# A change to a kernel

A Trainium2 kernel in Tile. Each change is traced through the code before it is run; then its result is given, and at the end why.

## The inputs

From the reference program:

~~~python
kernel_name = 'mk_conv_preact_d2_conv_nchw768_32eb48'
~~~

The reference program's inputs, by name, type and shape:

~~~text
x: float32 [2, 768, 64, 64]
L0_conv_in_proj_w: float32 [1536, 768]
L0_conv_conv_w: float32 [1536, 1, 3, 3]
L0_conv_conv_b: float32 [1536]
L0_conv_x_proj_w: float32 [56, 1536]
L0_conv_dt_w: float32 [1, 1536, 48]
L0_conv_dt_b: float32 [1, 1536]
L0_conv_A_log: float32 [1, 1536, 4]
L0_conv_D_param: float32 [1, 1536]
L0_conv_ln_g: float32 [1536]
L0_conv_ln_b: float32 [1536]
L0_conv_out_proj_w: float32 [768, 1536]
L1_conv_W_qkv: float32 [768, 768]
L1_conv_W_out: float32 [768, 768]
L1_conv_temp: float32 [12, 1]
~~~

## The kernel

This version passes the check below. Parts that the changes do not touch are left out, as marked.

~~~python
from contextlib import ExitStack
import concourse.bass as bass
import concourse.tile as tile
from concourse import mybir
from concourse._compat import with_exitstack
F32 = mybir.dt.float32
AF = mybir.ActivationFunctionType
ALU = mybir.AluOpType
AX = mybir.AxisListType
PSUM = bass.MemoryType.PSUM
DRAM = bass.MemoryType.DRAM
P = 128
NB, DM, H, W = 2, 768, 64, 64
L = H * W
DI = 2 * DM
R = DM // 16
NS = 4
RX = R + 2 * NS
KM = DM // P
KI = DI // P
G = 32
GC = DM // G
HEADS = 12
HD = DM // HEADS
EPS = 1e-5
TR = 8
TL = TR * W
NT = H // TR
NI = NB * NT
NQ0 = NI * KI
QL = 512
NQ = L // QL
NB4 = QL // P
PC_W, PC_A, PC_D, PC_CB, PC_DB, PC_G, PC_B, PC_N = 0, 9, 13, 14, 15, 16, 17, 18
EXPLN_SET = "natural_log_exp_and_others"
SILU_SET = "silu_and_others"
SOFTPLUS_SET = "softplus"
DMA_TAPS = (0, 2)
PE_TAPS = (1,)
AHEAD = 15
BEHIND = 12
N_SLOT = AHEAD + BEHIND + 9 + 9 + 2
N_MORE = 29
N_TAIL = BEHIND + 3 + AHEAD + 2
XD2 = 64
XM = XD2 + R
def group_norm_stats(nc, pool, ps_tile, mv, gavg, gsel, mean, rstd):
    def group_average(src, dst):
        pg = ps_tile("pg")
        for k in range(KM):
            nc.tensor.matmul(pg[:G, 0:1], gavg[:, k, :], src[:, k : k + 1], start=(k == 0), stop=(k == KM - 1))
        gs = pool.tile([G, 1], F32, tag="gn_g", name="gs")
        nc.vector.tensor_copy(gs, pg[:G, 0:1])
        pb = ps_tile("pb")
        for k in range(KM):
            nc.tensor.matmul(pb[:, k : k + 1], gsel[:, k, :], gs, start=True, stop=True)
        nc.vector.tensor_copy(dst, pb[:, :KM])
    cm = pool.tile([P, KM], F32, tag="gn_cm", name="cm")
    nc.vector.tensor_copy(cm, mv[:, :, 0])
    group_average(cm, mean)
    d = pool.tile([P, KM], F32, tag="gn_d", name="d")
    nc.vector.tensor_sub(d, cm, mean)
    nc.vector.tensor_mul(d, d, d)
    nc.vector.tensor_add(d, d, mv[:, :, 1])
    var = pool.tile([P, KM], F32, tag="gn_var", name="var")
    group_average(d, var)
    nc.vector.tensor_scalar_add(var, var, EPS)
    sd = pool.tile([P, KM], F32, tag="gn_sd", name="sd")
    nc.scalar.activation(sd, var, AF.Sqrt)
    nc.vector.reciprocal(rstd, sd)
@with_exitstack
def both_layers(
    ctx, tc, nc, consts, x, in_wP, xp_wP, dt_wP, out_wT, pc_in, comb_in, pick_in, xsum_in, gavg_in, gsel_in, wo_dr, bc_dr, x1, stats1,
    qkvP, woutP, temp_c, hcol_in, hsel_in, esel_in, out
):
    ident, ones, eps_c = consts
    wp = ctx.enter_context(tc.tile_pool(name="l0w", bufs=1))
    right = ExitStack()
    r0 = right.enter_context(tc.tile_pool(name="l0r", bufs=1, side="right"))
    pc = wp.tile([P, KI, PC_N], F32, name="pc")
    nc.sync.dma_start(pc, pc_in)
    comb = wp.tile([P, 2, P], F32, name="comb")
    nc.sync.dma_start(comb, comb_in)
    xsum = r0.tile([P, XM], F32, name="xsum")
    nc.sync.dma_start(xsum, xsum_in)
    pick = wp.tile([2, P + 1], F32, name="pick")
    nc.sync.dma_start(pick, pick_in)
    xp_w = r0.tile([P, KI, XD2], F32, name="xp_w")
    dt_w = r0.tile([XM, KI // 2, P], F32, name="dt_w")
    neg_a = r0.tile([P, KI, NS], F32, name="neg_a")
    bias_o = wp.tile([P, KM], F32, name="bias_o")
    xscale = [wp.tile([P, KM], F32, name=f"xscale{b}") for b in range(NB)]
    xbias = [wp.tile([P, KM], F32, name=f"xbias{b}") for b in range(NB)]
    xv = [x[b].rearrange("(k p) h w -> p k (h w)", p=P) for b in range(NB)]
    gp = ctx.enter_context(tc.tile_pool(name="l0gn", bufs=1))
    st_in = [gp.tile([P, KM, L // 512, 6], F32, name="st_in")] * NB
    mv_in = [gp.tile([P, KM, 2], F32, name=f"mv_in{b}") for b in range(NB)]
    xs_bufs = [r0.tile([P, TR + 2, W + 2], F32, name=f"xs{j}") for j in range(2)]
    carry = [r0.tile([P, 2, W], F32, name=f"carry{c}") for c in range(KI)]
    state = [r0.tile([P, NS], F32, name=f"state{c}") for c in range(KI)]
    zeros = r0.tile([P, W + 2], F32, name="zeros")
    nc.gpsimd.memset(zeros, 0.0)
    for xs in xs_bufs:
        nc.gpsimd.memset(xs, 0.0)
    for c in range(KI):
        nc.gpsimd.memset(carry[c][:, 0, :], 0.0)
    xd = r0.tile([XM, TL], F32, name="xd")
    rs = wp.tile([P, TL], F32, name="rs")
    slots = [wp.tile([P, TL], F32, name=f"u{j}") for j in range(N_SLOT)]
    def take():
        return slots.pop(0)
    give = slots.append
    wst = ctx.enter_context(tc.tile_pool(name="l0s", bufs=5))
    wk = ctx.enter_context(tc.tile_pool(name="l0wk", bufs=2))
    psA = ctx.enter_context(tc.tile_pool(name="l0_psa", bufs=1, space=PSUM))
    psC = ctx.enter_context(tc.tile_pool(name="l0_psc", bufs=1, space=PSUM))
    psZ = ctx.enter_context(tc.tile_pool(name="l0_psz", bufs=1, space=PSUM))
    psX = ctx.enter_context(tc.tile_pool(name="l0_psx", bufs=1, space=PSUM))
    psO = ctx.enter_context(tc.tile_pool(name="l0_pso", bufs=1, space=PSUM))
    psS = ctx.enter_context(tc.tile_pool(name="l0_pss", bufs=1, space=PSUM))
    acc = psC.tile([P, 512], F32, tag="acc", name="acc_mark")
    nc.tensor.matmul(acc, ident, xs_bufs[0][:, :TR, :W], start=True, stop=True)
    pieces = {}
    def gn_load(b, v):
        k, h = divmod(v, L // 512)
        if b == 0:
            pieces[b, v] = take()
        else:
            tag, bufs = (("delta", 3), ("sq", 3), ("du", 2))[v % 8 // 3]
            pieces[b, v] = wk.tile([P, 512], F32, tag=tag, name=f"xg{b}_{v}", bufs=bufs)
        nc.sync.dma_start(pieces[b, v], xv[b][:, k, h * 512 : (h + 1) * 512])
    def gn_piece(b, v):
        k, h = divmod(v, L // 512)
        piece = pieces.pop((b, v))
        nc.vector.bn_stats(st_in[b][:, k, h, :], piece)
        if b == 0:
            give(piece)
    def gn_finish(b):
        for k in range(KM):
            nc.vector.bn_aggr(mv_in[b][:, k, :], st_in[b][:, k, :, :])
        gavg = wst.tile([P, KM, G], F32, tag="w", name=f"gavg{b}")
        nc.sync.dma_start(gavg, gavg_in)
        gsel = wst.tile([G, KM, P], F32, tag="w", name=f"gsel{b}")
        nc.sync.dma_start(gsel, gsel_in)
        mean = gp.tile([P, KM], F32, name=f"xmean{b}")
        group_norm_stats(
            nc, gp, lambda name: psZ.tile([P, 512], F32, tag="pz", name=f"{name}{b}"), mv_in[b], gavg, gsel, mean, xscale[b]
        )
        nc.vector.tensor_scalar_mul(stats1[b][:, :, 2 * NT], mv_in[b][:, :, 0], -1.0)
        nc.vector.tensor_mul(xbias[b], mean, xscale[b])
        nc.vector.tensor_scalar_mul(xbias[b], xbias[b], -1.0)
    HM = DM // 2
    def out_weights_load(sp):
        wg = sp.tile([P, KI, DM], F32, name="wg")
        for k in range(0, KI, 3):
            nc.sync.dma_start(wg[:, k : k + 3, :], out_wT[k * P : (k + 3) * P, :].rearrange("(k p) m -> p k m", p=P))
        return wg
    def out_weights(sp, wg):
        gb = psO.tile([P, 2, 512], F32, tag="po", name="pgb")
        for e in range(2):
            for k in range(KI):
                nc.tensor.matmul(
                    gb[:2, e, :HM], pc[:, k, PC_G : PC_B + 1], wg[:, k, e * HM : (e + 1) * HM], start=(k == 0), stop=(k == KI - 1)
                )
        rows = sp.tile([2, 2, HM], F32, name="gb_rows")
        nc.scalar.copy(rows, gb[:2, :, :HM])
        rv = rows.rearrange("r e m -> r (e m)")
        pb = psS.tile([P, 512], F32, tag="st", name="pbo")
        for m in range(KM):
            nc.tensor.matmul(pb[:, m : m + 1], rv[:, m * P : (m + 1) * P], pick[:, P : P + 1], start=True, stop=True)
        nc.scalar.copy(bias_o, pb[:, :KM])
        wm = psO.tile([P, 2, 512], F32, tag="po", name="pwm")
        for e in range(2):
            nc.tensor.matmul(wm[:, e, :HM], pick[:, :P], rows[:, e, :], start=True, stop=True)
        wmean = sp.tile([P, 2, HM], F32, name="wmean")
# ... lines 176 to 179 left out
    def out_weights_store(wg, k):
        nc.sync.dma_start(
            wo_dr[:, k // 3, :, k % 3, :].rearrange("q p m -> p q m"), wg[:, k, :].rearrange("p (q m) -> p q m", m=2 * P)
        )
    us, deltas, dus, sqs, tms = {}, {}, {}, {}, {}
    xts, x0s, wis, wos, pas, accs, dgs, pxs, pzs, sts, pos, xrs = {}, {}, {}, {}, {}, {}, {}, {}, {}, {}, {}, {}
    def where(n):
        i, c = divmod(n, KI)
        return i, c, i // NT, i % NT
    def load_x(i, k):
        b, t = divmod(i, NT)
        xt = take()
        n = min(TL, L - W - t * TL)
        nc.sync.dma_start(xt[:, :n], xv[b][:, k, W + t * TL : W + t * TL + n])
        if n < TL and b + 1 < NB:
            nc.sync.dma_start(xt[:, n:], xv[b + 1][:, k, : TL - n])
        xts[i, k] = xt
    def norm_x(i, k):
        b, t = divmod(i, NT)
        n = min(TL, L - W - t * TL)
        for bb, c in ((b, slice(0, n)), (b + 1, slice(n, TL))):
            if bb < NB and c.start < TL:
                nc.scalar.activation(
                    xts[i, k][:, c], xts[i, k][:, c], AF.Identity, bias=xbias[bb][:, k : k + 1], scale=xscale[bb][:, k : k + 1]
                )
    def load_wi(n):
        w = wst.tile([P, KM, P], F32, tag="w", name=f"wi{n}")
        nc.sync.dma_start(w, in_wP[n % KI])
        wis[n] = w
    def load_wo(g):
        r = g % KI
        w = wst.tile([P, 3, 2 * P], F32, tag="w", name=f"wo{g}")
        nc.sync.dma_start(w, wo_dr[r // 4, r % 4])
        wos[g] = w
    def row0(n):
        if n == 0:
            x0s["tile"] = take()
            x0s[0] = x0s["tile"][:, : KM * W].rearrange("p (k w) -> p k w", w=W)
            nc.sync.dma_start(x0s[0], xv[0][:, :, :W])
            for k in range(KM):
                nc.scalar.activation(
                    x0s[0][:, k, :], x0s[0][:, k, :], AF.Identity, bias=xbias[0][:, k : k + 1], scale=xscale[0][:, k : k + 1]
                )
        p0 = psZ.tile([P, 512], F32, tag="pz", name=f"pa0_{n}")
        for k in range(KM):
            nc.tensor.matmul(p0[:, :W], wis[n][:, k, :], x0s[0][:, k, :], start=(k == 0), stop=(k == KM - 1))
        nc.scalar.copy(carry[n][:, 1, :], p0[:, :W])
        if n == KI - 1:
            give(x0s.pop("tile"))
    def in_proj(n):
        i, c, b, t = where(n)
        nn = TL if t < NT - 1 or b + 1 < NB else TL - W
        w = wis.pop(n)
        pa = psA.tile([P, 512], F32, tag="psa", name=f"pa{n}")
        for k in range(KM):
            nc.tensor.matmul(pa[:, :nn], w[:, k, :], xts[i, k][:, :nn], start=(k == 0), stop=(k == KM - 1))
        pas[n] = pa
        if c == KI - 1:
            for k in range(KM):
                give(xts.pop((i, k)))
    def in_proj_evict(n):
        i, c, b, t = where(n)
        pa = pas.pop(n)
        xs = xs_bufs[n % 2]
        nr = TR if t < NT - 1 else TR - 1
        nc.scalar.copy(xs[:, 0:2, 1 : W + 1], carry[c])
        nc.scalar.copy(xs[:, 2 : 2 + nr, 1 : W + 1], pa[:, : nr * W].rearrange("p (h w) -> p h w", w=W))
        if t < NT - 1:
            nc.scalar.copy(carry[c], pa[:, (TR - 2) * W :].rearrange("p (h w) -> p h w", w=W))
        else:
            nc.scalar.copy(xs[:, TR + 1, :], zeros)
            if b + 1 < NB:
                nc.scalar.copy(carry[c][:, 0, :], zeros[:, :W])
                nc.scalar.copy(carry[c][:, 1, :], pa[:, (TR - 1) * W :])
    def dma_taps(a):
        return DMA_TAPS if a >= AHEAD else ()
    def diag(a):
        c = a % KI
        dg = wk.tile([P, len(PE_TAPS), P], F32, tag="dg", name=f"dg{a}")
        for q, j in enumerate(PE_TAPS):
            nc.scalar.activation(dg[:, q, :], ident, AF.Copy, scale=pc[:, c, PC_W + j : PC_W + j + 1])
        dgs[a] = dg
    def tap_act(a):
        acc = psC.tile([P, 512], F32, tag="acc", name=f"acc{a}")
        nc.scalar.activation(
            acc.rearrange("p (h w) -> p h w", w=W), xs_bufs[a % 2][:, 1 : 1 + TR, 1 : 1 + W], AF.Copy,
            scale=pc[:, a % KI, PC_W + 4 : PC_W + 5],
        )
        accs[a] = acc
    def taps_act(a):
        xs, c = xs_bufs[a % 2], a % KI
        tms[a] = (tm_bufs[a % 2], tm_bufs[2])
        for tm, j in zip(tms[a], DMA_TAPS):
            dy, dx = divmod(j, 3)
            nc.scalar.activation(
                tm.rearrange("p (h w) -> p h w", w=W), xs[:, dy : dy + TR, dx : dx + W], AF.Copy,
                scale=pc[:, c, PC_W + j : PC_W + j + 1],
            )
    def taps_dma_sum(a):
        nc.gpsimd.dma_start(*tms[a], accum_op=ALU.add)
    def taps_dma(a):
        nc.gpsimd.dma_start(us[a], tms.pop(a)[0], accum_op=ALU.add)
    def taps_pe(a):
        xs, dg = xs_bufs[a % 2], dgs.pop(a)
        for q, j in enumerate(PE_TAPS):
            dy, dx = divmod(j, 3)
            nc.tensor.matmul(
                accs[a], dg[:, q, :], xs[:, dy : dy + TR, dx : dx + W], start=False, stop=(q == len(PE_TAPS) - 1),
                skip_group_check=True,
            )
    def taps_dve(a):
        c = a % KI
        taps = [j for j in range(9) if j != 4 and j not in PE_TAPS + dma_taps(a)]
        xs, acc = xs_bufs[a % 2], accs.pop(a).rearrange("p (h w) -> p h w", w=W)
        u = take()
        us[a] = u
        for j in taps:
            dy, dx = divmod(j, 3)
            dst = u.rearrange("p (h w) -> p h w", w=W) if j == taps[-1] else acc
            nc.vector.scalar_tensor_tensor(
                dst, xs[:, dy : dy + TR, dx : dx + W], pc[:, c, PC_W + j : PC_W + j + 1], acc, ALU.mult, ALU.add
            )
    def silu(a):
        nc.scalar.activation(us[a], us[a], AF.Silu, bias=pc[:, a % KI, PC_CB : PC_CB + 1])
    def x_proj_pair(a):
        i, c, b, t = where(a)
        if c == 0:
            pxs[i] = psX.tile([P, 512], F32, tag="px", name=f"px{i}")
        for e in range(2):
            nc.tensor.matmul(
                pxs[i][e * XD2 : (e + 1) * XD2, :], xp_w[:, c + e, :], us[a + e], start=(c == 0), stop=(c == KI - 2)
            )
    def x_halves(i):
        xe = wk.tile([P, TL], F32, tag="o", name=f"xe{i}", bufs=1)
        nc.scalar.copy(xe, pxs.pop(i))
        pxs["halves"] = xe
    def x_sum(i):
        px = psX.tile([P, 512], F32, tag="px", name=f"pxs{i}")
        nc.tensor.matmul(px[:XM, :], xsum, pxs.pop("halves"), start=True, stop=True)
        pxs["sum"] = px
    def x_dbl(i):
        nc.scalar.copy(xd, pxs.pop("sum")[:XM, :])
        nc.sync.dma_start(bc_dr[i], xd[R : R + 2 * NS, :])
    def load_bc(i, h):
        nc.sync.dma_start(bc[:, h * NS : (h + 1) * NS, :], bc_dr[i][h * NS : (h + 1) * NS, :].partition_broadcast(P))
    def dt_pair(g):
        pz = psZ.tile([P, 2, 512], F32, tag="pz", name=f"pz{g}")
        for e in range(2):
            r = slice(e * XD2, e * XD2 + R)
            nc.tensor.matmul(pz[:, e, :], dt_w[r, (g % KI) // 2, :], xd[r, :], start=True, stop=True)
        pzs[g] = pz
    def softplus_pair(g):
        pz = pzs.pop(g)
        for e in range(2):
            deltas[g + e] = wk.tile([P, TL], F32, tag="delta", name=f"dl{g + e}", bufs=3)
            nc.scalar.activation(deltas[g + e], pz[:, e, :], AF.Softplus, bias=pc[:, (g + e) % KI, PC_DB : PC_DB + 1])
    def exps(g):
        c = g % KI
        for n in range(NS):
            nc.scalar.activation(das[g % 2][:, n, 1:], deltas[g], AF.Exp, scale=neg_a[:, c, n : n + 1])
    def du(g):
        dus[g] = wk.tile([P, TL], F32, tag="du", name=f"du{g}")
        nc.gpsimd.tensor_mul(dus[g], deltas.pop(g), us[g])
    def sum1(g):
        da = das[g % 2]
        nc.gpsimd.tensor_add(da[:, 0:2, 1:], da[:, 0:2, 1:], da[:, 2:4, 1:])
    def sum2(g):
        da = das[g % 2]
        nc.gpsimd.tensor_add(ysum, da[:, 0, 1:], da[:, 1, 1:])
    def d_times_u(g):
        nc.scalar.activation(us[g], us[g], AF.Copy, scale=pc[:, g % KI, PC_D : PC_D + 1])
    def y_dma(g):
        nc.gpsimd.dma_start(us[g], ysum, accum_op=ALU.add)
    def scan(g):
        i, c, b, t = where(g)
        nc.vector.tensor_mul(s[:, :, 1:], dus.pop(g).unsqueeze(1).to_broadcast([P, NS, TL]), bc[:, :NS, :])
        sf = s.rearrange("p n l -> p (n l)")
        nc.vector.tensor_tensor_scan(sf, das[g % 2].rearrange("p n l -> p (n l)"), sf, 0.0, ALU.mult, ALU.add)
    def state_in(g):
        i, c, b, t = where(g)
        nc.scalar.copy(s[:, :, 0], state[c] if t else zeros[:, :NS])
    def times_c(g):
        nc.vector.tensor_mul(das[g % 2][:, :, 1:], s[:, :, 1:], bc[:, NS:, :])
    def state_out(g):
        i, c, b, t = where(g)
        if t < NT - 1:
            nc.scalar.copy(state[c], s[:, :, TL])
    def square(g):
        sqs[g] = wk.tile([P, TL], F32, tag="sq", name=f"sq{g}", bufs=3)
        nc.scalar.activation(sqs[g], us[g], AF.Square)
    def sums_pair(g):
        i, c, b, t = where(g)
        if c == 0:
            sts[i] = psS.tile([P, 512], F32, tag="st", name=f"st{i}")
        st = sts[i]
        for j in range(4):
            e = j % 2
            src = us[g + e] if j < 2 else sqs.pop(g + e)
            nc.tensor.matmul(st[32 * j : 32 * (j + 1), :], ones[:, :32], src, start=(c == 0), stop=(c == KI - 2))
    def norm_sums(i):
        pt = wk.tile([P, TL], F32, tag="sq", name=f"pt{i}", bufs=3)
        nc.scalar.copy(pt, sts.pop(i))
        sqs["pt"] = pt
    def norm_rs(i):
        pt = sqs.pop("pt")
        pm = psZ.tile([P, 2, 512], F32, tag="pz", name=f"pm{i}")
        for e in range(2):
            nc.tensor.matmul(pm[:, e, :], comb[:, e, :], pt, start=True, stop=True)
        mu2 = wk.tile([P, TL], F32, tag="sq", name=f"mu2_{i}", bufs=3)
        nc.scalar.activation(mu2, pm[:, 0, :], AF.Square)
        return pm, mu2
    def norm_rs2(i, pm, mu2):
        nc.vector.scalar_tensor_tensor(mu2, mu2, -1.0, pm[:, 1, :], ALU.mult, ALU.add)
        nc.vector.tensor_scalar_max(mu2, mu2, 0.0)
        nc.scalar.activation(rs, mu2, AF.Ln, bias=eps_c)
        nc.scalar.activation(rs, rs, AF.Exp, scale=-0.5)
    def load_xr(g):
        i, r = (g - BEHIND) // KI, g % KI
        b, t = divmod(i, NT)
        for e in range(2):
            m = 2 * (r // 4) + e
            xr = take()
            nc.sync.dma_start(xr, xv[b][:, m, t * TL : (t + 1) * TL])
            xrs[i, m] = xr
    def out_proj(g):
        i, r = (g - BEHIND) // KI, g % KI
        w = wos.pop(g)
        if r % 4 == 0:
            pos[0] = psO.tile([P, 2, 512], F32, tag="po", name=f"po{g}")
        po = pos[0]
        for kk in range(3):
            k = 3 * (r % 4) + kk
            for e in range(2):
                nc.tensor.matmul(
                    po[:, e, :], w[:, kk, e * P : (e + 1) * P], us[i * KI + k], start=(k == 0), stop=(k == KI - 1)
                )
            if r // 4 == 2:
                give(us.pop(i * KI + k))
    def out_evict(g):
        po = pos[0]
        i, r = (g - 1 - BEHIND) // KI, (g - 1) % KI
        b, t = divmod(i, NT)
        for e in range(2):
            m = 2 * (r // 4) + e
            xr = xrs[i, m]
            nc.vector.tensor_mul(po[:, e, :], po[:, e, :], rs)
            nc.vector.scalar_tensor_tensor(xr, po[:, e, :], bias_o[:, m : m + 1], xr, ALU.add, ALU.add)
            nc.sync.dma_start(x1[b][m * P : (m + 1) * P, t * TL : (t + 1) * TL], xr)
    def out_sums(g):
        i, r = (g - 3 - BEHIND) // KI, (g - 3) % KI
        b, t = divmod(i, NT)
        for e in range(2):
            m = 2 * (r // 4) + e
            xr = xrs.pop((i, m))
            junk = wk.tile([P, TL], F32, tag="o", name=f"jk{g}_{e}", bufs=1)
            for q, f in enumerate((AF.Identity, AF.Square)):
                nc.scalar.activation(
                    junk, xr, f, bias=stats1[b][:, m, 2 * NT : 2 * NT + 1], accum_out=stats1[b][:, m, q * NT + t : q * NT + t + 1]
                )
            give(xr)
    scale1 = [gp.tile([P, KM], F32, name=f"scale1_{b}") for b in range(NB)]
    bias1 = [gp.tile([P, KM], F32, name=f"bias1_{b}") for b in range(NB)]
    ss = [gp.tile([P, KM, NQ], F32, name=f"ss{b}") for b in range(NB)]
    x1s, w1s, pis, pits, ats, dots, phs = {}, {}, {}, {}, {}, {}, {}
    def gn_next(b):
        mv = gp.tile([P, KM, 2], F32, name=f"mv1_{b}")
        for q in range(2):
            nc.vector.tensor_reduce(mv[:, :, q], stats1[b][:, :, q * NT : (q + 1) * NT], AX.X, ALU.add)
        nc.vector.tensor_scalar_mul(mv, mv, 1.0 / L)
        sq = gp.tile([P, KM], F32, name=f"msq{b}")
        nc.vector.tensor_mul(sq, mv[:, :, 0], mv[:, :, 0])
        nc.vector.tensor_sub(mv[:, :, 1], mv[:, :, 1], sq)
        nc.vector.tensor_scalar_max(mv[:, :, 1], mv[:, :, 1], 0.0)
        nc.vector.tensor_sub(mv[:, :, 0], mv[:, :, 0], stats1[b][:, :, 2 * NT])
        gavg = wst.tile([P, KM, G], F32, tag="w", name=f"gavg1_{b}")
        nc.sync.dma_start(gavg, gavg_in)
        gsel = wst.tile([G, KM, P], F32, tag="w", name=f"gsel1_{b}")
        nc.sync.dma_start(gsel, gsel_in)
        mean = gp.tile([P, KM], F32, name=f"mean1_{b}")
        group_norm_stats(
            nc, gp, lambda name: psZ.tile([P, 512], F32, tag="pz", name=f"{name}1_{b}"), mv, gavg, gsel, mean, scale1[b]
        )
        nc.vector.tensor_mul(bias1[b], mean, scale1[b])
        nc.vector.tensor_scalar_mul(bias1[b], bias1[b], -1.0)
    def load_x1(b, j, k):
        x1s[b, j, k] = take()
        nc.sync.dma_start(x1s[b, j, k], x1[b][k * P : (k + 1) * P, j * QL : (j + 1) * QL])
    def norm_x1(b, j, k):
        nc.scalar.activation(
            x1s[b, j, k], x1s[b, j, k], AF.Identity, bias=bias1[b][:, k : k + 1], scale=scale1[b][:, k : k + 1]
        )
    def load_w1(name, src):
        w = wst.tile([P, KM, P], F32, tag="w", name=name)
        nc.sync.dma_start(w, src)
        return w
    def p1_mm(d, w, pa, ks):
        b, j, m = d
        for k in ks:
            nc.tensor.matmul(pa, w[:, k, :], x1s[b, j, k], start=(k == 0), stop=(k == KM - 1))
        if m == KM - 1 and ks[-1] == KM - 1:
            for k in range(KM):
                give(x1s.pop((b, j, k)))
    def p1_evict(d, pa):
        b, j, m = d
        w = take()
        nc.scalar.copy(w, pa)
        junk = wk.tile([P, TL], F32, tag="o", name=f"jk1_{b}_{j}_{m}", bufs=1)
        nc.scalar.activation(junk, w, AF.Square, accum_out=ss[b][:, m, j : j + 1])
        w1s[b, m, j] = w
    def p3_load(d):
        b, j, m = d
        xr = take()
        nc.sync.dma_start(xr, x1[b][m * P : (m + 1) * P, j * QL : (j + 1) * QL])
        return load_w1(f"wo1_{b}_{j}_{m}", woutP[m]), xr
    def p3_scale(d, w):
        nc.gpsimd.tensor_mul(w, w, ats[d[0]].unsqueeze(2).to_broadcast([P, KM, P]))
    def p3_mm(d, w, po, ks):
        b, j, m = d
        for k in ks:
            nc.tensor.matmul(po, w[:, k, :], w1s[b, k, j], start=(k == 0), stop=(k == KM - 1))
        if m == KM - 1 and ks[-1] == KM - 1:
            for k in range(KM):
                give(w1s.pop((b, k, j)))
    def p3_evict(d, po, xr):
        b, j, m = d
        nc.vector.tensor_add(xr, po, xr)
        nc.sync.dma_start(out[b][m * P : (m + 1) * P, j * QL : (j + 1) * QL], xr)
        give(xr)
    TILES1 = [(b, j) for b in range(NB) for j in range(NQ)]
    P1 = [("p1", (b, j, m)) for b, j in TILES1 for m in range(KM)]
    P3 = [[("p3", (b, j, m)) for j in range(NQ) for m in range(KM)] for b in range(NB)]
    n1 = KM * NQ
# ... lines 512 to 514 left out
    order += P1[n1 + 42 :] + P3[0][KM + 30 :] + P3[1]
    ready, scaled, cur = {}, set(), {"p": 0}
    def next_x1(d):
        at = TILES1.index(d[:2]) + 1
        return [TILES1[at] + (k,) for k in range(d[2] + 1)] if at < len(TILES1) else []
    def half_a():
        p = cur["p"]
        kind, d = order[p]
        for q in range(p, min(p + 4, len(order))):
            if q not in ready:
                kq, dq = order[q]
                ready[q] = (load_w1(f"wq{q}", qkvP[dq[2]]),) if kq == "p1" else p3_load(dq)
        for q in range(p, min(p + 3, len(order))):
            if order[q][0] == "p3" and q not in scaled and order[q][1][0] in ats:
                p3_scale(order[q][1], ready[q][0])
                scaled.add(q)
        if kind == "p1":
            cur["new"] = [t for t in next_x1(d) if t not in x1s]
            for t in cur["new"]:
                load_x1(*t)
        bank, tag = ((psA, "psa"), (psC, "acc"))[p % 2]
        cur["ps"] = bank.tile([P, 512], F32, tag=tag, name=f"mm{p}")
        (p1_mm if kind == "p1" else p3_mm)(d, ready[p][0], cur["ps"], range(3))
    def half_b():
        p = cur["p"]
        kind, d = order[p]
        (p1_mm if kind == "p1" else p3_mm)(d, ready[p][0], cur["ps"], range(3, KM))
        if kind == "p1":
            p1_evict(d, cur["ps"])
            for t in cur["new"]:
                norm_x1(*t)
        else:
            p3_evict(d, cur["ps"], ready[p][1])
        ready[p] = None
        cur["p"] += 1
    def product(n=1):
        for _ in range(n):
            half_a()
            half_b()
    def squares(b, j):
        for m in range(KM):
            w2 = take()
            nc.scalar.activation(w2, w1s[b, m, j], AF.Square)
            sqs[b, j, m] = w2
    def head_weights(b):
        nrm = gp.tile([P, KM], F32, name=f"nrm{b}")
        nc.vector.tensor_reduce(nrm, ss[b], AX.X, ALU.add)
        nc.vector.tensor_scalar_max(nrm, nrm, 1e-24)
        nc.vector.reciprocal(nrm, nrm)
        nc.vector.tensor_mul(nrm, nrm, temp)
        nc.vector.tensor_mul(gcol, hcol, nrm.unsqueeze(2).to_broadcast([P, KM, 32]))
    def head_rows(b, j):
        pr = psX.tile([P, 512], F32, tag="px", name=f"pr{b}_{j}")
        for m in range(KM):
            w2 = sqs.pop((b, j, m))
            r = 32 * (m % 4)
            nc.tensor.matmul(pr[r : r + 32, :], gcol[:, m, :], w2, start=(m < 4), stop=(m in (2, 3, 4, 5)))
            give(w2)
        lt = wk.tile([P, QL], F32, tag="du", name=f"lt{b}_{j}", bufs=2)
        nc.scalar.copy(lt, pr)
        pits["lt"] = lt
    def head_columns(b, j):
        pl = psX.tile([P, 512], F32, tag="px", name=f"pl{b}_{j}")
        plv = pl[:, : NB4 * HEADS].rearrange("p (q h) -> p q h", h=HEADS)
        lt = pits.pop("lt")
        for q in range(NB4):
            nc.tensor.matmul(plv[:, q, :], lt[:, q * P : (q + 1) * P], hsel, start=True, stop=True)
        pis["l"] = plv
    def softmax_a(b, j):
        plv = pis.pop("l")
        mx = small.tile([P, NB4], F32, tag="mx", name=f"mx{b}_{j}")
        nc.vector.tensor_reduce(mx, plv, AX.X, ALU.max)
        e = small.tile([P, NB4, HEADS], F32, tag="e", name=f"e{b}_{j}")
        nc.vector.tensor_sub(e, plv, mx.unsqueeze(2).to_broadcast([P, NB4, HEADS]))
        nc.scalar.activation(e, e, AF.Exp)
        pis["e"] = e
    def softmax_b(b, j):
        e = pis.pop("e")
        sm = small.tile([P, NB4], F32, tag="sm", name=f"sm{b}_{j}")
# ... lines 594 to 599 left out
        pt = psS.tile([P, 512], F32, tag="st", name=f"pt{b}_{j}")
# ... lines 601 to 604 left out
        pit = wk.tile([P, QL], F32, tag="delta", name=f"pit{b}_{j}", bufs=3)
        nc.scalar.copy(pit, pt)
        pits[b, j] = pit
    def spread(b, j, ms):
        for m in ms:
            if m in (0, 4):
                pits["z"] = psZ.tile([P, 2, 512], F32, tag="pz", name=f"ppz{b}_{j}_{m}")
            if m == 2:
                pits["o"] = psO.tile([P, 2, 512], F32, tag="po", name=f"ppo{b}_{j}")
            pb = pits["o" if m in (2, 3) else "z"][:, m % 2, :]
            r = 32 * (m % 4)
            nc.tensor.matmul(pb, esel[r : r + HEADS, m, :], pits[b, j][r : r + HEADS, :], start=True, stop=True)
            pits[b, j, m] = pb
    def times_pi(b, j, ms):
        for m in ms:
            w, v = w1s[b, m, j], take()
            nc.vector.tensor_mul(v, pits.pop((b, j, m)), w)
            w1s[b, m, j] = v
            pis[b, j, m] = w
    def pi_sums(b, j, ms):
        for m in ms:
            w = pis.pop((b, j, m))
            nc.vector.tensor_tensor_reduce(w, w1s[b, m, j], w, 1.0, 0.0, ALU.mult, ALU.add, dots[b][:, m, j : j + 1])
            give(w)
    def attention(b, lead, more):
        dots[b] = gp1.tile([P, KM, NQ], F32, name=f"dots{b}")
        phs[b] = gp1.tile([P, NQ, HEADS], F32, name=f"ph{b}")
# ... lines 632 to 659 left out
        ph = gp1.tile([P, HEADS], F32, name=f"phs{b}")
        nc.vector.tensor_reduce(ph, phs[b].rearrange("p j h -> p h j"), AX.X, ALU.add)
        product()
        pp = psS.tile([P, 512], F32, tag="st", name=f"pp{b}")
        nc.tensor.matmul(pp[:, :HEADS], ones, ph, start=True, stop=True)
        ppv = pp[:, :HEADS].rearrange("p (m e) -> p m e", e=2)
        rp = gp1.tile([P, KM], F32, name=f"rp{b}")
# ... lines 667 to 670 left out
        at = gp1.tile([P, KM], F32, name=f"at{b}")
# ... lines 672 to 678 left out
    N_PIECE = KM * (L // 512)
    PER_STEP = 3
    with tc.manual_schedule():
# ... lines 682 to 694 left out
        def step(g, prep=None):
            a, n = g + AHEAD, g + AHEAD + 2
            v = n
            do_b, do_c = 0 <= g < NQ0, BEHIND <= g < NQ0 + BEHIND
            if n + 1 < NQ0:
                load_wi(n + 1)
            elif NQ0 <= n + 1 < NQ0 + N_TAIL:
                wis[n + 1] = load_w1(f"wq_{n}", qkvP[(n + 1) % KM])
            if BEHIND <= g + 1 < NQ0 + BEHIND:
                load_wo(g + 1)
            if do_c and g % 4 == 3:
                load_xr(g)
            if n < KI:
                row0(n)
            for q in range(v * PER_STEP, min((v + 1) * PER_STEP, N_PIECE)):
                gn_load(1, q)
            xd_now = g % KI == KI - 2 and 0 <= g // KI + 1 < NI
            if xd_now:
                x_halves(g // KI + 1)
            if g % 2 == 1 and 0 <= g + 1 < NQ0:
                dt_pair(g + 1)
            if n < NQ0:
                in_proj(n)
            elif n < NQ0 + N_TAIL:
                pas[n] = psA.tile([P, 512], F32, tag="psa", name=f"pq{n}")
                p1_mm(P1[n - NQ0][1], wis.pop(n), pas[n], range(KM))
            if g % 2 == 0 and 0 <= g - 4 < NQ0:
                sums_pair(g - 4)
            if xd_now:
                x_sum(g // KI + 1)
            if BEHIND < g <= NQ0 + BEHIND and (g - BEHIND) % 4 == 0:
                out_evict(g)
            if 0 <= a < NQ0:
                taps_dve(a)
            for q in range((v - 1) * PER_STEP, min(v * PER_STEP, N_PIECE)):
                if q >= 0:
                    gn_piece(1, q)
            if BEHIND + 2 < g and (g - BEHIND) % 4 == 2:
                out_sums(g)
            if 0 <= a + 1 < NQ0:
                diag(a + 1)
            do_silu = g % 4 == 1 and 0 < a <= NQ0
            do_soft = g % 2 == 1 and 0 <= g + 1 < NQ0
            if do_silu:
                nc.scalar.preload_act_table_set(SILU_SET)
# ... lines 740 to 750 left out
            if n < NQ0:
                in_proj_evict(n)
                i, c, b, t = where(n)
                if i + 1 < NI:
                    for k in {6: [0], 7: [1], 8: [2], 11: [3, 4, 5]}.get(c, []):
                        load_x(i + 1, k)
                    for k in {8: [0], 9: [1], 10: [2], 11: [3, 4, 5]}.get(c, []):
                        norm_x(i + 1, k)
                else:
                    for k in {6: [0], 7: [1], 8: [2], 11: [3, 4, 5]}.get(c, []):
                        load_x1(0, 0, k)
# ... lines 762 to 769 left out
                    norm_x1(0, d[1] + 1, k)
            if AHEAD <= a + 1 < NQ0:
                taps_act(a + 1)
            if 0 <= g - 2 < NQ0:
                square(g - 2)
            if g % KI == 2 and BEHIND < g < NQ0 + BEHIND:
                norm_sums(g // KI - 1)
            rs_now = g % KI == 3 and BEHIND < g < NQ0 + BEHIND
            if rs_now:
                pm, mu2 = norm_rs(g // KI - 1)
            if 0 <= g - 1 < NQ0:
                sum1(g - 1)
            if do_b:
                du(g)
            if 0 <= g - 1 < NQ0:
                sum2(g - 1)
                y_dma(g - 1)
            if AHEAD <= a < NQ0:
                taps_dma(a)
            if AHEAD <= a + 1 < NQ0:
                taps_dma_sum(a + 1)
            if do_b:
                scan(g)
                if g % KI == KI - 1 and g + 1 < NQ0:
                    load_bc(g // KI + 1, 0)
            if rs_now:
                norm_rs2(g // KI - 1, pm, mu2)
            if do_b:
                d_times_u(g)
            if g == -1:
# ... lines 800 to 805 left out
            if do_b:
                times_c(g)
                if g % KI == KI - 1 and g + 1 < NQ0:
                    load_bc(g // KI + 1, 1)
            if 0 <= g + 1 < NQ0:
                state_in(g + 1)
            if do_c:
                out_proj(g)
            if 0 <= a + 1 < NQ0:
                taps_pe(a + 1)
            if prep:
                prep()
# ... lines 818 to 824 left out
        with tc.tile_pool(name="l0st", bufs=1, side="right") as sp:
            wg = out_weights_load(sp)
            for g in range(-AHEAD - 2, -1):
                step(g, (lambda: out_weights(sp, wg)) if g == -AHEAD + 5 else None)
                if g >= -AHEAD + 7:
                    for k in ((g + AHEAD - 7) * 2, (g + AHEAD - 7) * 2 + 1):
                        if k < KI:
                            out_weights_store(wg, k)
        late = right.enter_context(tc.tile_pool(name="l0l", bufs=1, side="right"))
        bc = late.tile([P, 2 * NS, TL], F32, name="bc")
        ysum = late.tile([P, TL], F32, name="ysum")
        tm_bufs = [late.tile([P, TL], F32, name=f"tm{j}") for j in range(3)]
        das = [late.tile([P, NS, TL + 1], F32, name=f"da{j}") for j in range(2)]
        for da in das:
            nc.gpsimd.memset(da[:, :, 0], 0.0)
        s = late.tile([P, NS, TL + 1], F32, name="s")
        for g in range(-1, NQ0 + 1):
            step(g)
        right.close()
        gp1 = ctx.enter_context(tc.tile_pool(name="l1c", bufs=1, side="right"))
        small = ctx.enter_context(tc.tile_pool(name="l1k", bufs=2, side="right"))
        slots += [gp1.tile([P, TL], F32, name=f"v{j}") for j in range(N_MORE)]
        temp = gp1.tile([P, KM], F32, name="temp")
        nc.sync.dma_start(temp, temp_c)
        hcol = gp1.tile([P, KM, 32], F32, name="hcol")
        nc.sync.dma_start(hcol, hcol_in)
        gcol = gp1.tile([P, KM, 32], F32, name="gcol")
        hsel = gp1.tile([P, HEADS], F32, name="hsel")
        nc.sync.dma_start(hsel, hsel_in)
        esel = gp1.tile([P, KM, P], F32, name="esel")
        nc.sync.dma_start(esel, esel_in)
        pi4 = [gp1.tile([P, NB4, 4, 32], F32, name=f"pi4_{j}") for j in range(2)]
        for pi in pi4:
            nc.gpsimd.memset(pi, 0.0)
        for g in range(NQ0 + 1, NQ0 + BEHIND + 3):
            step(g)
        product(2)
        gn_next(1)
# ... lines 863 to 868 left out
def mamba_then_attention(
    ctx, tc, x, in_wP, xp_wP, dt_wP, out_wT, pc_in, comb_in, pick_in, xsum_in, qkvP, woutP, temp_c, ident_in, gavg_in, gsel_in, hcol_in, hsel_in, esel_in, out
):
    nc = tc.nc
    keep = ctx.enter_context(tc.tile_pool(name="keep", bufs=1))
    dram = ctx.enter_context(tc.tile_pool(name="dram", bufs=1, space=DRAM))
    x1 = [dram.tile([DM, L], F32, name=f"x1_{b}") for b in range(NB)]
    stats1 = [keep.tile([P, KM, 2 * NT + 1], F32, name=f"stats1_{b}") for b in range(NB)]
    ident = keep.tile([P, P], F32, name="ident")
    nc.sync.dma_start(ident, ident_in)
    ones = keep.tile([P, P], F32, name="ones")
    nc.vector.memset(ones, 1.0)
    eps_c = keep.tile([P, 1], F32, name="eps_c")
    nc.vector.memset(eps_c, EPS)
    consts = (ident, ones, eps_c)
    wo_dr = dram.tile([KM // 2, KI // 3, P, 3, 2 * P], F32, name="wo_dr")
    bc_dr = [dram.tile([2 * NS, TL], F32, name=f"bc_dr{i}") for i in range(NI)]
# ... lines 886 to 889 left out
def kernel(**inputs):
# ... lines 891 to 894 left out
    def rows(v, n):
        return v.reshape(KI, P, n).transpose(1, 0, 2)
# ... lines 897 to 911 left out
    gavg = np.zeros((DM, G), np.float32)
    gavg[ch, ch // GC] = 1.0 / GC
    gsel = np.zeros((G, DM), np.float32)
# ... lines 915 to 930 left out
    def by_chunk(w):
        return w.T.reshape(KM, P, -1, P).transpose(2, 1, 0, 3)
# ... lines 933 to 936 left out
    xsum = np.zeros((P, XM), np.float32)
# ... lines 938 to 966 left out
    args = {
        k: nc.dram_tensor(k, v.shape, mybir.dt.from_np(v.dtype), kind="ExternalInput").ap() for k, v in arrays.items()
    }
    out = nc.dram_tensor("out", (NB, DM, H, W), F32, kind="ExternalOutput").ap()
# ... lines 971 to 975 left out
~~~

## The check

Each version is built for the chip and then run in the instruction-level simulator with its race detector on. The run must end, and the outputs must be finite and agree with the reference within bounds. A version can fail by a data race, a semaphore race, a deadlock, NaN or inf, wrong values, a read of memory that it has not written, or a refusal by the build. The simulator fills memory that was never written with NaN and refuses most reads of bytes that still belong to an earlier tile. Tile gives a tile its slot at its first write; tiles of one tag take their slots in the order in which the code first writes them, while other ready work may be reordered; a deadlock over slots is found when the kernel is built.

## Change 1, to the kernel above

~~~diff
--- before.py
+++ after.py
@@ -40,6 +40,7 @@
 AHEAD = 15
 BEHIND = 12
 N_SLOT = AHEAD + BEHIND + 9 + 9 + 2
+N_WEIGHT = 4
 N_MORE = 29
 N_TAIL = BEHIND + 3 + AHEAD + 2
 XD2 = 64
@@ -53,7 +54,7 @@
         nc.vector.tensor_copy(gs, pg[:G, 0:1])
         pb = ps_tile("pb")
         for k in range(KM):
-            nc.tensor.matmul(pb[:, k : k + 1], gsel[:, k, :], gs, start=True, stop=True)
+            nc.tensor.matmul(pb[:, k : k + 1], gsel[k], gs, start=True, stop=True)
         nc.vector.tensor_copy(dst, pb[:, :KM])
     cm = pool.tile([P, KM], F32, tag="gn_cm", name="cm")
     nc.vector.tensor_copy(cm, mv[:, :, 0])
@@ -110,7 +111,11 @@
     def take():
         return slots.pop(0)
     give = slots.append
-    wst = ctx.enter_context(tc.tile_pool(name="l0s", bufs=5))
+    wst = [wp.tile([P, KM * P], F32, name=f"w{j}") for j in range(N_WEIGHT)]
+    def take_w(chunks):
+        return wst.pop(0).rearrange("p (k m) -> p k m", k=chunks)
+    def give_w(w):
+        wst.append(w.rearrange("p k m -> p (k m)"))
     wk = ctx.enter_context(tc.tile_pool(name="l0wk", bufs=2))
     psA = ctx.enter_context(tc.tile_pool(name="l0_psa", bufs=1, space=PSUM))
     psC = ctx.enter_context(tc.tile_pool(name="l0_psc", bufs=1, space=PSUM))
@@ -135,17 +140,26 @@
         nc.vector.bn_stats(st_in[b][:, k, h, :], piece)
         if b == 0:
             give(piece)
+    def gn_weights():
+        held = [take() for _ in range(3)]
+        gavg = held[0][:, : KM * G].rearrange("p (k g) -> p k g", g=G)
+        nc.sync.dma_start(gavg, gavg_in)
+        gsel = []
+        for h in range(2):
+            t = held[1 + h][:G, : KM // 2 * P].rearrange("g (k p) -> g k p", p=P)
+            nc.sync.dma_start(t, gsel_in[:, h * (KM // 2) : (h + 1) * (KM // 2), :])
+            gsel += [t[:, k, :] for k in range(KM // 2)]
+        return gavg, gsel, held
     def gn_finish(b):
         for k in range(KM):
             nc.vector.bn_aggr(mv_in[b][:, k, :], st_in[b][:, k, :, :])
-        gavg = wst.tile([P, KM, G], F32, tag="w", name=f"gavg{b}")
-        nc.sync.dma_start(gavg, gavg_in)
-        gsel = wst.tile([G, KM, P], F32, tag="w", name=f"gsel{b}")
-        nc.sync.dma_start(gsel, gsel_in)
+        gavg, gsel, held = gn_weights()
         mean = gp.tile([P, KM], F32, name=f"xmean{b}")
         group_norm_stats(
             nc, gp, lambda name: psZ.tile([P, 512], F32, tag="pz", name=f"{name}{b}"), mv_in[b], gavg, gsel, mean, xscale[b]
         )
+        for t in held:
+            give(t)
         nc.vector.tensor_scalar_mul(stats1[b][:, :, 2 * NT], mv_in[b][:, :, 0], -1.0)
         nc.vector.tensor_mul(xbias[b], mean, xscale[b])
         nc.vector.tensor_scalar_mul(xbias[b], xbias[b], -1.0)
@@ -203,12 +217,12 @@
                     xts[i, k][:, c], xts[i, k][:, c], AF.Identity, bias=xbias[bb][:, k : k + 1], scale=xscale[bb][:, k : k + 1]
                 )
     def load_wi(n):
-        w = wst.tile([P, KM, P], F32, tag="w", name=f"wi{n}")
+        w = take_w(KM)
         nc.sync.dma_start(w, in_wP[n % KI])
         wis[n] = w
     def load_wo(g):
         r = g % KI
-        w = wst.tile([P, 3, 2 * P], F32, tag="w", name=f"wo{g}")
+        w = take_w(3)
         nc.sync.dma_start(w, wo_dr[r // 4, r % 4])
         wos[g] = w
     def row0(n):
@@ -234,6 +248,7 @@
         for k in range(KM):
             nc.tensor.matmul(pa[:, :nn], w[:, k, :], xts[i, k][:, :nn], start=(k == 0), stop=(k == KM - 1))
         pas[n] = pa
+        give_w(w)
         if c == KI - 1:
             for k in range(KM):
                 give(xts.pop((i, k)))
@@ -310,12 +325,13 @@
                 pxs[i][e * XD2 : (e + 1) * XD2, :], xp_w[:, c + e, :], us[a + e], start=(c == 0), stop=(c == KI - 2)
             )
     def x_halves(i):
-        xe = wk.tile([P, TL], F32, tag="o", name=f"xe{i}", bufs=1)
+        xe = take()
         nc.scalar.copy(xe, pxs.pop(i))
         pxs["halves"] = xe
     def x_sum(i):
         px = psX.tile([P, 512], F32, tag="px", name=f"pxs{i}")
-        nc.tensor.matmul(px[:XM, :], xsum, pxs.pop("halves"), start=True, stop=True)
+        nc.tensor.matmul(px[:XM, :], xsum, pxs["halves"], start=True, stop=True)
+        give(pxs.pop("halves"))
         pxs["sum"] = px
     def x_dbl(i):
         nc.scalar.copy(xd, pxs.pop("sum")[:XM, :])
@@ -340,16 +356,15 @@
     def du(g):
         dus[g] = wk.tile([P, TL], F32, tag="du", name=f"du{g}")
         nc.gpsimd.tensor_mul(dus[g], deltas.pop(g), us[g])
+    def ysums(g, n):
+        return ysum[:, n * (1 + g % 2), :]
     def sum1(g):
         da = das[g % 2]
-        nc.gpsimd.tensor_add(da[:, 0:2, 1:], da[:, 0:2, 1:], da[:, 2:4, 1:])
-    def sum2(g):
-        da = das[g % 2]
-        nc.gpsimd.tensor_add(ysum, da[:, 0, 1:], da[:, 1, 1:])
+        nc.gpsimd.tensor_add(ysum[:, 0 : 2 + g % 2 : 1 + g % 2, :], da[:, 0:2, 1:], da[:, 2:4, 1:])
     def d_times_u(g):
         nc.scalar.activation(us[g], us[g], AF.Copy, scale=pc[:, g % KI, PC_D : PC_D + 1])
-    def y_dma(g):
-        nc.gpsimd.dma_start(us[g], ysum, accum_op=ALU.add)
+    def y_dma(g, n):
+        nc.gpsimd.dma_start(us[g], ysums(g, n), accum_op=ALU.add)
     def scan(g):
         i, c, b, t = where(g)
         nc.vector.tensor_mul(s[:, :, 1:], dus.pop(g).unsqueeze(1).to_broadcast([P, NS, TL]), bc[:, :NS, :])
@@ -404,6 +419,7 @@
     def out_proj(g):
         i, r = (g - BEHIND) // KI, g % KI
         w = wos.pop(g)
+        give_w(w)
         if r % 4 == 0:
             pos[0] = psO.tile([P, 2, 512], F32, tag="po", name=f"po{g}")
         po = pos[0]
@@ -431,7 +447,8 @@
         for e in range(2):
             m = 2 * (r // 4) + e
             xr = xrs.pop((i, m))
-            junk = wk.tile([P, TL], F32, tag="o", name=f"jk{g}_{e}", bufs=1)
+            junk = take()
+            give(junk)
             for q, f in enumerate((AF.Identity, AF.Square)):
                 nc.scalar.activation(
                     junk, xr, f, bias=stats1[b][:, m, 2 * NT : 2 * NT + 1], accum_out=stats1[b][:, m, q * NT + t : q * NT + t + 1]
@@ -451,14 +468,13 @@
         nc.vector.tensor_sub(mv[:, :, 1], mv[:, :, 1], sq)
         nc.vector.tensor_scalar_max(mv[:, :, 1], mv[:, :, 1], 0.0)
         nc.vector.tensor_sub(mv[:, :, 0], mv[:, :, 0], stats1[b][:, :, 2 * NT])
-        gavg = wst.tile([P, KM, G], F32, tag="w", name=f"gavg1_{b}")
-        nc.sync.dma_start(gavg, gavg_in)
-        gsel = wst.tile([G, KM, P], F32, tag="w", name=f"gsel1_{b}")
-        nc.sync.dma_start(gsel, gsel_in)
+        gavg, gsel, held = gn_weights()
         mean = gp.tile([P, KM], F32, name=f"mean1_{b}")
         group_norm_stats(
             nc, gp, lambda name: psZ.tile([P, 512], F32, tag="pz", name=f"{name}1_{b}"), mv, gavg, gsel, mean, scale1[b]
         )
+        for t in held:
+            give(t)
         nc.vector.tensor_mul(bias1[b], mean, scale1[b])
         nc.vector.tensor_scalar_mul(bias1[b], bias1[b], -1.0)
     def load_x1(b, j, k):
@@ -468,14 +484,16 @@
         nc.scalar.activation(
             x1s[b, j, k], x1s[b, j, k], AF.Identity, bias=bias1[b][:, k : k + 1], scale=scale1[b][:, k : k + 1]
         )
-    def load_w1(name, src):
-        w = wst.tile([P, KM, P], F32, tag="w", name=name)
+    def load_w1(src):
+        w = take_w(KM)
         nc.sync.dma_start(w, src)
         return w
     def p1_mm(d, w, pa, ks):
         b, j, m = d
         for k in ks:
             nc.tensor.matmul(pa, w[:, k, :], x1s[b, j, k], start=(k == 0), stop=(k == KM - 1))
+        if ks[-1] == KM - 1:
+            give_w(w)
         if m == KM - 1 and ks[-1] == KM - 1:
             for k in range(KM):
                 give(x1s.pop((b, j, k)))
@@ -483,20 +501,23 @@
         b, j, m = d
         w = take()
         nc.scalar.copy(w, pa)
-        junk = wk.tile([P, TL], F32, tag="o", name=f"jk1_{b}_{j}_{m}", bufs=1)
+        junk = take()
         nc.scalar.activation(junk, w, AF.Square, accum_out=ss[b][:, m, j : j + 1])
+        give(junk)
         w1s[b, m, j] = w
     def p3_load(d):
         b, j, m = d
         xr = take()
         nc.sync.dma_start(xr, x1[b][m * P : (m + 1) * P, j * QL : (j + 1) * QL])
-        return load_w1(f"wo1_{b}_{j}_{m}", woutP[m]), xr
+        return load_w1(woutP[m]), xr
     def p3_scale(d, w):
         nc.gpsimd.tensor_mul(w, w, ats[d[0]].unsqueeze(2).to_broadcast([P, KM, P]))
     def p3_mm(d, w, po, ks):
         b, j, m = d
         for k in ks:
             nc.tensor.matmul(po, w[:, k, :], w1s[b, k, j], start=(k == 0), stop=(k == KM - 1))
+        if ks[-1] == KM - 1:
+            give_w(w)
         if m == KM - 1 and ks[-1] == KM - 1:
             for k in range(KM):
                 give(w1s.pop((b, k, j)))
@@ -523,7 +544,7 @@
         for q in range(p, min(p + 4, len(order))):
             if q not in ready:
                 kq, dq = order[q]
-                ready[q] = (load_w1(f"wq{q}", qkvP[dq[2]]),) if kq == "p1" else p3_load(dq)
+                ready[q] = (load_w1(qkvP[dq[2]]),) if kq == "p1" else p3_load(dq)
         for q in range(p, min(p + 3, len(order))):
             if order[q][0] == "p3" and q not in scaled and order[q][1][0] in ats:
                 p3_scale(order[q][1], ready[q][0])
@@ -699,7 +720,7 @@
             if n + 1 < NQ0:
                 load_wi(n + 1)
             elif NQ0 <= n + 1 < NQ0 + N_TAIL:
-                wis[n + 1] = load_w1(f"wq_{n}", qkvP[(n + 1) % KM])
+                wis[n + 1] = load_w1(qkvP[(n + 1) % KM])
             if BEHIND <= g + 1 < NQ0 + BEHIND:
                 load_wo(g + 1)
             if do_c and g % 4 == 3:
@@ -718,14 +739,14 @@
             elif n < NQ0 + N_TAIL:
                 pas[n] = psA.tile([P, 512], F32, tag="psa", name=f"pq{n}")
                 p1_mm(P1[n - NQ0][1], wis.pop(n), pas[n], range(KM))
-            if g % 2 == 0 and 0 <= g - 4 < NQ0:
-                sums_pair(g - 4)
+            if g % 2 == 1 and 0 <= g - 5 < NQ0:
+                sums_pair(g - 5)
             if xd_now:
                 x_sum(g // KI + 1)
+            if 0 <= a < NQ0:
+                taps_dve(a)
             if BEHIND < g <= NQ0 + BEHIND and (g - BEHIND) % 4 == 0:
                 out_evict(g)
-            if 0 <= a < NQ0:
-                taps_dve(a)
             for q in range((v - 1) * PER_STEP, min(v * PER_STEP, N_PIECE)):
                 if q >= 0:
                     gn_piece(1, q)
@@ -770,20 +791,19 @@
                     norm_x1(0, d[1] + 1, k)
             if AHEAD <= a + 1 < NQ0:
                 taps_act(a + 1)
-            if 0 <= g - 2 < NQ0:
-                square(g - 2)
-            if g % KI == 2 and BEHIND < g < NQ0 + BEHIND:
-                norm_sums(g // KI - 1)
+            if 0 <= g - 3 < NQ0:
+                square(g - 3)
             rs_now = g % KI == 3 and BEHIND < g < NQ0 + BEHIND
             if rs_now:
-                pm, mu2 = norm_rs(g // KI - 1)
+                norm_sums(g // KI - 1)
             if 0 <= g - 1 < NQ0:
                 sum1(g - 1)
             if do_b:
                 du(g)
             if 0 <= g - 1 < NQ0:
-                sum2(g - 1)
-                y_dma(g - 1)
+                y_dma(g - 1, 0)
+            if 0 <= g - 2 < NQ0:
+                y_dma(g - 2, 1)
             if AHEAD <= a < NQ0:
                 taps_dma(a)
             if AHEAD <= a + 1 < NQ0:
@@ -792,8 +812,6 @@
                 scan(g)
                 if g % KI == KI - 1 and g + 1 < NQ0:
                     load_bc(g // KI + 1, 0)
-            if rs_now:
-                norm_rs2(g // KI - 1, pm, mu2)
             if do_b:
                 d_times_u(g)
             if g == -1:
@@ -811,6 +829,8 @@
                 state_in(g + 1)
             if do_c:
                 out_proj(g)
+            if rs_now:
+                norm_rs2(g // KI - 1, *norm_rs(g // KI - 1))
             if 0 <= a + 1 < NQ0:
                 taps_pe(a + 1)
             if prep:
@@ -832,13 +852,13 @@
                             out_weights_store(wg, k)
         late = right.enter_context(tc.tile_pool(name="l0l", bufs=1, side="right"))
         bc = late.tile([P, 2 * NS, TL], F32, name="bc")
-        ysum = late.tile([P, TL], F32, name="ysum")
+        ysum = late.tile([P, 3, TL], F32, name="ysum")
         tm_bufs = [late.tile([P, TL], F32, name=f"tm{j}") for j in range(3)]
         das = [late.tile([P, NS, TL + 1], F32, name=f"da{j}") for j in range(2)]
         for da in das:
             nc.gpsimd.memset(da[:, :, 0], 0.0)
         s = late.tile([P, NS, TL + 1], F32, name="s")
-        for g in range(-1, NQ0 + 1):
+        for g in range(-1, NQ0 + 2):
             step(g)
         right.close()
         gp1 = ctx.enter_context(tc.tile_pool(name="l1c", bufs=1, side="right"))
@@ -856,7 +876,7 @@
         pi4 = [gp1.tile([P, NB4, 4, 32], F32, name=f"pi4_{j}") for j in range(2)]
         for pi in pi4:
             nc.gpsimd.memset(pi, 0.0)
-        for g in range(NQ0 + 1, NQ0 + BEHIND + 3):
+        for g in range(NQ0 + 2, NQ0 + BEHIND + 3):
             step(g)
         product(2)
         gn_next(1)
~~~

### Trace

**Step 1, the diff in order.**
- `N_WEIGHT = 4`. `gsel[k]` replaces a slice of one tile.
- Pool `l0s` (tag `w`, 5 bufs) becomes four tiles `w0..w3` in `wp`, handed out by `take_w`/`give_w`.
- `gn_weights` takes three 512-column slots for `gavg` and two halves of `gsel`. `gn_finish` and `gn_next` use it.
- `load_wi`, `load_wo` and `load_w1` take weights. `in_proj`, `out_proj`, `p1_mm` and `p3_mm` return them.
- `x_halves`, `out_sums` and `p1_evict` use slots in place of tag `o`.
- `ysum` grows to [P,3,TL]. `sum1` writes it, `sum2` goes, and `y_dma` runs twice per chunk.
- `sums_pair` moves to g-5 (odd g), `square` to g-3, and `norm_sums` to g%12==3. `norm_rs` and `norm_rs2` follow `out_proj`. `out_evict` follows `taps_dve`.
- `right.close()` comes one step later.

**Step 2, do four weight tiles suffice?** At a middle step `wi(n)` and `wo(g)` are held. `load_wi(n+1)` and `load_wo(g+1)` make 4 before `in_proj(n)` and `out_proj(g)` return two. The count is exactly 4, never 5. In the tail, the last n is NQ0+BEHIND+AHEAD+4 = NQ0+31, and `n + 1 < NQ0 + N_TAIL` (32) makes NQ0+31 the last load, so nothing is left over. `wo(203)` is consumed at g=203. Then `half_a` keeps p..p+3, which is 4, and `half_b` returns p before p+4 is loaded. In `out_proj`, `give_w(w)` precedes the matmuls, but no `take_w` lies between, so the next load is traced after them and Tile orders it by the tile's accesses. `p (k m)` with k=6 gives m=128, and with k=3 gives 256; both come from 768 columns. Where the first `load_wi(0)` stands is left out.

**Step 3, `gn_weights` shapes.** `held[0][:, :192]` is [128,6,32]. Each `gsel` half is [32,384] viewed as [32,3,128], filled from `gsel_in[:, 0:3, :]` and `[:, 3:6, :]`. List entries 0..5 are [32,128], legal as lhsT against `gs` [32,1]. All bytes are written by DMA before the matmuls read them, and `give` follows the reads. It closes.

**Step 4, `ysum`.** Even g: slice 0:2:1, slots 0 and 1. Odd g: 0:3:2, slots 0 and 2. `ysums(g,1)` is slot 1 or 2 by the same parity.
- Step 1: `sum1(0)` writes 0,1; `y_dma(0,0)` reads 0.
- Step 2: `sum1(1)` writes 0,2; `y_dma(1,0)` reads 0; `y_dma(0,1)` reads 1, still intact.
- Step 3: `sum1(2)` writes 0,1 after that read; `y_dma(1,1)` reads 2.

The sum da0+da2 plus da1+da3 is complete. `d_times_u(g)` runs in step g, before both accumulates, so the scaling by D is not applied to y. Could the two accumulating DMAs onto `us[g]` lose an addition? The Trainium skill (DMA: Bandwidth & Descriptors) warns that an accumulate needs the earlier DMA's semaphore. Both name the same tile `us[g]`, so Tile's write-after-write tracking supplies that wait. The last, `y_dma(191,1)`, is at step 193, inside `range(-1, NQ0 + 2)` and before `right.close()`.

**Step 5, readers of `us`.** Chunk c is final after step c+2. `square(c)` is at c+3. `sums_pair(g-5)` reads chunks g-5 and g-4, squared at steps g-2 and g-1. For odd g, g-5 is even, so pairs start at even c. `out_proj` at r=3 needs at most chunk g-4, final at step g-2. At r=0 it needs at most g-10. These close.

**Step 6, norm chain and tag `sq`.** At r=3, `sums_pair` handles c=10 and closes the group, then `norm_sums` reads it. The new `st` tile begins at r=5, so the one-buffer `psS` is clear. For `sq` (3 bufs): at r=3 the two old squares are released, then c0's square, `pt` and `mu2` fill three. The c1 square at r=4 must take a slot other than c0's, since c0 is read at r=5. Would strict rotation deadlock there? Tile allocates from a free pool, and `pt` and `mu2` are released at r=3 by the matmuls and by the `Ln` into `rs`, with nothing they need coming later. It closes.

**Step 7, `rs` and `pz`.** `rs` for tile i is written at r=3 after `out_proj` and read by `out_evict` at r=4, 8 and next r=0; the next write is r=3. The order holds, first use g=16 included. `pm` takes the single `pz` late in step r=3, and its readers finish in that step before `dt_pair` at r=5. That step's own `dt_pair` is traced earlier; its `softplus_pair` call is in left-out lines. `out_evict` still precedes `out_proj`'s next `po` tile.

**Step 8, do the 47 slots suffice?** At g=12q+r, `us` peaks at r=8: chunks g-20..g+15, 36 slots. `xts` is 6 and `xrs` 2: 44. At r=5: 33+9+2=44. `x_halves` at r=10 and `junk` at r=2, 6, 10 fall on lower counts. `gn_finish` and `gn_next` call points are left out; three slots fit beside these typical counts (at most 44).

A tight place is g=176 (n=193): `us` 36, x1s 6, `xrs` 2, w1s 2 after the second evict: 46, plus the new `junk`: exactly 47. One more x1 piece loaded before that evict would empty the list and stop the build. The tail's x1 loads are in left-out lines, so this is open. After g=176 no new `us` is made and each `out_proj` of r 9..11 returns three. At g=193, before the 29 extra slots arrive, the count is 12 `us`, about 19 w1s, at most about 12 x1s, 2 `xrs` and one `junk`: 46. It fits.

**Step 9, junk returned early.** `give(junk)` before its two writes in `out_sums`: no `take` comes between, so the next owner's write is traced after them. `p1_evict` gives after use. `xe` is fully written from `px`'s 128 rows, both halves covered by `x_proj_pair`.

**Step 10, space and legality.** Freed: one weight buffer of 3072 bytes and tag `o`'s 2048, total 5120 per partition. Added: 4096 for `ysum`. The sum falls by 1024 while `late` is open. GpSimd's `tensor_add` has only SBUF operands, with matching [128,2,512] shapes.

**Step 11, weighing.** No printed line yields a race, stale read or wrong value. The riskiest new access is the double-accumulated `ysum`, closed by the parity slot in `ysums` and by Tile's ordering on `us[g]`. The remaining doubt is the slot list around g=176 and in the partly hidden attention phase, where an empty list would be a build failure. The forecast is a pass.

Verdict before the run: it passes the check (chance of passing: 82 in 100).

### Result

The version passed the check.

## Why change 1 passed

A near version deadlocked:

~~~text
DeadlockException: Deadlock detected!
Tile gsel1_1_13978 (needed by I-13979, InstDMACopy from kernel.py::458) is waiting for a slot of tag 'w' of pool 'l0s' (bufs=4); all of that tag's slots are held by gavg1_1_13976, wq2_13935, wq3_13937, wq4_13954.
If the tiles on a line above must be live at the same time, raise bufs= for their tag or give some of them another tag.
  line 972, in kernel: with tile.TileContext(nc) as tc:
~~~

From that version to this one (the hunks that bear on the fault; 10 others are left out):

~~~diff
--- before.py
+++ after.py
@@ -111,5 +112,9 @@
         return slots.pop(0)
     give = slots.append
-    wst = ctx.enter_context(tc.tile_pool(name="l0s", bufs=4))
+    wst = [wp.tile([P, KM * P], F32, name=f"w{j}") for j in range(N_WEIGHT)]
+    def take_w(chunks):
+        return wst.pop(0).rearrange("p (k m) -> p k m", k=chunks)
+    def give_w(w):
+        wst.append(w.rearrange("p k m -> p (k m)"))
     wk = ctx.enter_context(tc.tile_pool(name="l0wk", bufs=2))
     psA = ctx.enter_context(tc.tile_pool(name="l0_psa", bufs=1, space=PSUM))
@@ -136,15 +141,24 @@
         if b == 0:
             give(piece)
+    def gn_weights():
+        held = [take() for _ in range(3)]
+        gavg = held[0][:, : KM * G].rearrange("p (k g) -> p k g", g=G)
+        nc.sync.dma_start(gavg, gavg_in)
+        gsel = []
+        for h in range(2):
+            t = held[1 + h][:G, : KM // 2 * P].rearrange("g (k p) -> g k p", p=P)
+            nc.sync.dma_start(t, gsel_in[:, h * (KM // 2) : (h + 1) * (KM // 2), :])
+            gsel += [t[:, k, :] for k in range(KM // 2)]
+        return gavg, gsel, held
     def gn_finish(b):
         for k in range(KM):
             nc.vector.bn_aggr(mv_in[b][:, k, :], st_in[b][:, k, :, :])
-        gavg = wst.tile([P, KM, G], F32, tag="w", name=f"gavg{b}")
-        nc.sync.dma_start(gavg, gavg_in)
-        gsel = wst.tile([G, KM, P], F32, tag="w", name=f"gsel{b}")
-        nc.sync.dma_start(gsel, gsel_in)
+        gavg, gsel, held = gn_weights()
         mean = gp.tile([P, KM], F32, name=f"xmean{b}")
         group_norm_stats(
             nc, gp, lambda name: psZ.tile([P, 512], F32, tag="pz", name=f"{name}{b}"), mv_in[b], gavg, gsel, mean, xscale[b]
         )
+        for t in held:
+            give(t)
         nc.vector.tensor_scalar_mul(stats1[b][:, :, 2 * NT], mv_in[b][:, :, 0], -1.0)
         nc.vector.tensor_mul(xbias[b], mean, xscale[b])
@@ -453,12 +469,11 @@
         nc.vector.tensor_scalar_max(mv[:, :, 1], mv[:, :, 1], 0.0)
         nc.vector.tensor_sub(mv[:, :, 0], mv[:, :, 0], stats1[b][:, :, 2 * NT])
-        gavg = wst.tile([P, KM, G], F32, tag="w", name=f"gavg1_{b}")
-        nc.sync.dma_start(gavg, gavg_in)
-        gsel = wst.tile([G, KM, P], F32, tag="w", name=f"gsel1_{b}")
-        nc.sync.dma_start(gsel, gsel_in)
+        gavg, gsel, held = gn_weights()
         mean = gp.tile([P, KM], F32, name=f"mean1_{b}")
         group_norm_stats(
             nc, gp, lambda name: psZ.tile([P, 512], F32, tag="pz", name=f"{name}1_{b}"), mv, gavg, gsel, mean, scale1[b]
         )
+        for t in held:
+            give(t)
         nc.vector.tensor_mul(bias1[b], mean, scale1[b])
         nc.vector.tensor_scalar_mul(bias1[b], bias1[b], -1.0)
@@ -478,4 +493,6 @@
         for k in ks:
             nc.tensor.matmul(pa, w[:, k, :], x1s[b, j, k], start=(k == 0), stop=(k == KM - 1))
+        if ks[-1] == KM - 1:
+            give_w(w)
         if m == KM - 1 and ks[-1] == KM - 1:
             for k in range(KM):
~~~

The place most easily broken is `gn_next(1)`, called right after `product(2)`. In `half_a`, `range(p, min(p + 4, len(order)))` loads products 0 to 3 at p=0 and 4 at p=1. Products 0 and 1 are finished, so the weights of 2, 3 and 4 are live and unused: three of four buffers.

The near version then asked tag `w` for two more, `gavg1_1` and `gsel1_1`. `group_norm_stats` needs both before its results are complete, so five tiles stood against `bufs=4`. The message lists exactly those holders: `gavg1_1_13976, wq2_13935, wq3_13937, wq4_13954`. The three `wq` tiles are released only by products coded after `gn_next(1)`.

Here `held = [take() for _ in range(3)]` puts both matrices into tiles of the 512-column list, which serves 47 + 29 = 76 tiles by then, some of them in use. `gsel`, 768 columns wide, is split into two halves of 384. The weights stay at three live of four, and `give_w(w)` at `ks[-1] == KM - 1` returns each before the next is taken. The kernel before the change had `bufs=5`, exactly enough for 3 + 2.

The deciding rule comes from the message: tiles live together need that many slots of their tag. The near version was stopped at the build, so it has no simulator run.

On a chip. No chip run of this version is shown, and a pass in the simulator leaves that open.

The trace in hindsight. The forecast was right. Steps 2 and 3 carry it: four weight tiles in steps and in `half_a`, and `gn_weights` fed from `slots`. Neither counted three waiting weights plus two matrices at `gn_next(1)`, the place where four buffers failed in the near version.

Step 8 is false in "`gn_finish` and `gn_next` call points are left out": `gn_next(1)` is printed after `product(2)`, with 76 slots in all, free or in use, so the 47-slot figures do not describe it. The peak of 47 at g=176 recounts (36+6+2+2+1) if the left-out lines evict each tail product in its own step and load no further x1 piece before that.

Step 8's doubt rested on left-out x1 loads and evictions, and step 2's on the place of `load_wi(0)`. The pass settles both for the build: neither list ran empty.

To carry over. When a tag shared by prefetched weights and occasional matrices loses a buffer, count the prefetched tiles still unused at each occasional call, such as `gn_next(1)` after `product(2)`, and not only in the steady loop.
